# A change to a kernel

A Trainium2 kernel in raw Bass for eight cores. Each change is traced through the code before it is run; then its result is given, and at the end why.

## The inputs

From the reference program:

~~~python
kernel_name = 'mk_seq_preln_d1_jaxref_1024_e91f5b'
~~~

The reference program's inputs, by name, type and shape, before any split over the cores:

~~~text
L0_attn_x: float32 [8, 2048, 1024]
L0_attn_time_decay: float32 [1024]
L0_attn_time_first: float32 [1024]
L0_attn_time_mix_k: float32 [1, 1, 1024]
L0_attn_time_mix_v: float32 [1, 1, 1024]
L0_attn_time_mix_r: float32 [1, 1, 1024]
L0_attn_W_key: float32 [1024, 1024]
L0_attn_W_value: float32 [1024, 1024]
L0_attn_W_receptance: float32 [1024, 1024]
L0_attn_W_output: float32 [1024, 1024]
L0_ffn_router_w: float32 [1024, 16]
L0_ffn_router_bias: float32 [16]
L0_ffn_expert_gate_w: float32 [15, 1024, 512]
L0_ffn_expert_up_w: float32 [15, 1024, 512]
L0_ffn_expert_down_w: float32 [15, 512, 1024]
L0_ffn_conv_w: float32 [512, 1024, 3]
L0_ffn_shared_up_w: float32 [1024, 512]
L0_ffn_shared_down_w: float32 [512, 1024]
~~~

## The kernel

This version passes the check below. Parts that the changes do not touch are left out, as marked.

~~~python
import numpy as np
import concourse.bass as bass
import concourse.mybir as mybir
from concourse.bass_utils import run_bass_kernel_spmd
from contextlib import ExitStack
F32 = mybir.dt.float32
BF16 = mybir.dt.bfloat16
I32 = mybir.dt.int32
U32 = mybir.dt.uint32
AF = mybir.ActivationFunctionType
OP = mybir.AluOpType
AX = mybir.AxisListType
B, T, C = 8, 2048, 1024
CC = 8
NT = T // 128
NCH = 4
NE = 15
I = 512
ICC = 4
EPS = 1e-5
CAP = 320
NS = NE * CAP
PASSES = -(-T // CAP)
TOKTILES = [(o, min(128, CAP - o)) for o in range(0, CAP, 128)]
S_LAST = NCH - 1
NZ = -(-NS // 512)
class Done:
    def __init__(self, sem, ms, px):
        self.sem, self.ms, self.px, self.v = sem, ms, px, 0
    def __call__(self, inst, key=None):
        inst.then_inc(self.sem, 1)
        self.v += 1
        if key is not None:
            self.ms[self.px + ":" + key] = self.v
def build_one(ms, rec):
    nc = bass.Bass("TRN2", target_bir_lowering=False)
    def MS(key):
        return 1 if rec else ms[key]
    def dram(name, shape, dt=F32, kind="ExternalInput"):
        return nc.dram_tensor(name, shape, dt, kind=kind)
    x_d = dram("x", [T, C])
    wk_d, wv_d, wr_d, wo_d = (dram(n, [C, C]) for n in ("wk", "wv", "wr", "wo"))
    par_d = dram("par", [128, 40])
    cst_d = dram("cst", [128, 48])
    tri_d = dram("tri", [128, 256])
    gw_d = dram("gw", [NE, C, I])
    uw_d = dram("uw", [NE, C, I])
    dw_d = dram("dw", [NE, I, C])
    cw_d = dram("cw", [3, C, I])
    su_d = dram("su", [C, I])
    sd_d = dram("sd", [I, C])
    rw_d = dram("rw", [C, 16])
    x1_d = dram("x1_d", [T, C], F32, "Internal")
    ln2_d = dram("ln2_d", [T, C], BF16, "Internal")
    xg_d = dram("xg_d", [NS + T, C], BF16, "Internal")
    yr_d = dram("yr_d", [NS + T, C], F32, "Internal")
    out_d = dram("out", [T, C], F32, "ExternalOutput")
    BASE = 16512
    pos = [BASE]
    def place(name, shape, dt, off=None):
        n = int(np.prod(shape[1:])) * (2 if dt == BF16 else 4)
        if off is None:
            off = pos[0]
            pos[0] += -(-n // 32) * 32
        return nc.alloc_sbuf_tensor_at(name, shape, dt, offset=off), off
    wqkv, o_a = place("wqkv", [128, 3, CC, C], BF16)
    wo, o_b = place("wo_sb", [128, CC, C], BF16)
    mix0, o_m0 = place("mix0", [128, 3, CC, 512], BF16)
    mix1, o_m1 = place("mix1", [128, 3, CC, 512], BF16)
    mix = [mix0, mix1]
    lnT, o_lt = place("lnT", [128, CC, 528], BF16)
    ln2T, o_l2 = place("ln2T", [128, CC, 512], BF16)
    yT0, o_y = place("yT0", [128, CC, 512], BF16)
    yT1, _ = place("yT1", [128, CC, 512], BF16)
    yT = [yT0, yT1]
    xr0, o_x = place("xr0", [128, C], F32)
    xr1, _ = place("xr1", [128, C], F32)
    xr = [xr0, xr1]
    lt1, _ = place("ln1tok1", [128, C], BF16)
    lt0, _ = place("ln1tok0", [128, C], BF16)
    ln1tok = [lt0, lt1]
    x1r0, o_x1 = place("x1r0", [128, C], F32)
    x1r1, _ = place("x1r1", [128, C], F32)
# ... lines 84 to 88 left out
    den, _ = place("den", [128, 512], F32)
    par, _ = place("par_sb", [128, 40], F32)
    cst, _ = place("cst_sb", [128, 48], F32)
    tri, _ = place("tri_sb", [128, 256], BF16)
    rwS, _ = place("rw_sb", [128, CC, 16], BF16)
    ewt, _ = place("ewt", [128, CC], F32)
    eut, _ = place("eut", [128, CC], F32)
    epst, _ = place("epst", [128, 1], F32)
    car, _ = place("car", [128, CC, 2], F32)
    st1 = [place(f"st1_{i}", [128, 8], F32)[0] for i in range(2)]
    st2 = [place(f"st2_{i}", [128, 8], F32)[0] for i in range(2)]
    lg, _ = place("lg", [128, 4, 16], F32)
    m8, _ = place("m8", [128, 4, 8], F32)
    i8, _ = place("i8", [128, 4, 8], U32)
    oh, _ = place("oh", [128, 4, 2, 16], F32)
    ohr, _ = place("ohr", [128, 4, 2, 16], F32)
    ohb, _ = place("ohb", [128, 4, 16], BF16)
    dl, _ = place("dl", [128, 4, 20], F32)
    rkf, _ = place("rkf", [128, 4, 16], F32)
    cnt, _ = place("cnt", [128, 16], F32)
    ssum, _ = place("ssum", [128, 4], F32)
    okt, _ = place("okt", [128, NT, 2], F32)
    kpt, _ = place("kpt", [128, NT, 2], F32)
    slt, _ = place("slt", [128, NT, 2], F32)
    ef, _ = place("ef", [128, NT, 2], F32)
    rk, _ = place("rk", [128, NT, 2], F32)
    wraw, _ = place("wraw", [128, NT, 2], F32)
    wm, _ = place("wm", [128, NT, 2], F32)
    idx, _ = place("idx", [128, 2, NT], I32)
    flg, _ = place("flg", [128, 1], F32)
    flg_i, _ = place("flg_i", [128, 1], I32)
    assert pos[0] <= 212863, pos[0]
    wsl = [place(f"wsl{j}", [128, 4096], BF16, o_a + 8192 * j)[0] for j in range(6)]
    wsl += [place(f"wsl{6 + j}", [128, 4096], BF16, o_m1 + 8192 * j)[0] for j in range(3)]
    xgT = [place(f"xgT{j}", [128, CC, CAP], BF16, o_b + 5120 * j)[0] for j in range(3)]
    cwS, _ = place("cwS", [128, 24, I], BF16, o_m0)
    suS, _ = place("suS", [128, CC, I], BF16, o_lt)
    sdS, _ = place("sdS", [128, ICC, C], BF16, o_l2)
    hS = [place(f"hS{j}", [128, ICC, 512], BF16, o_y + 4096 * j)[0] for j in range(4)]
    lnS = [place(f"lnS{j}", [128, CC, 528], BF16, o)[0] for j, o in enumerate((o_x, o_t))]
    sg = [place(f"sg{j}", [128, 512], F32, o_t + 8448 + 2048 * j)[0] for j in range(2)]
    ysb = [place(f"ysb{j}", [128, C], F32, o_x1 + 4096 * j)[0] for j in range(2)]
    hE = [place(f"hE{j}", [128, ICC, CAP], BF16, o_x1 + 8192 + 4096 * j)[0] for j in range(2)]
    fx = [place(f"fx{j}", [128, C], F32, o_a + 12288 * j)[0] for j in range(4)]
    fy = [[place(f"fy{j}_{c}", [128, C], F32, o_a + 12288 * j + 4096 * (c + 1))[0] for c in range(2)]
          for j in range(4)]
    U = lambda cc: par[:, cc:cc + 1]
    TM = lambda b, cc: par[:, 16 + 8 * b + cc:17 + 8 * b + cc]
    IOTA = cst[:, 0:16]
    RB = cst[:, 16:32]
    TOK = cst[:, 32:48]
    TRI = tri[:, 0:128]
    ONES = tri[:, 128:256]
    cur = lnT[:, :, 16:528]
    prev = lnT[:, :, 15:527]
    def slot_view(m):
        if m % 3 == 2:
            return wsl[m % 9].rearrange("p (k o) -> p k o", k=ICC)
        return wsl[m % 9].rearrange("p (k o) -> p k o", k=CC)
    def w_src(m):
        return (gw_d, uw_d, dw_d)[m % 3][m // 3].rearrange("(k p) o -> p k o", p=128)
    with ExitStack() as st:
        sem = lambda n: st.enter_context(nc.semaphore(n))
        ps = st.enter_context(nc.psum_tensor("ps", [128, 8, 512], F32))
        s_pe, s_dv, s_sc = sem("s_pe"), sem("s_dv"), sem("s_sc")
        s_par, s_rw = sem("s_par"), sem("s_rw")
        s_w = [[sem(f"s_w{b}{h}") for h in range(2)] for b in range(3)]
        s_wo = sem("s_wo")
        s_x = [sem(f"s_x{i}") for i in range(2)]
        s_x1l = [sem(f"s_x1l{i}") for i in range(2)]
        s_x1s = [sem(f"s_x1s{i}") for i in range(2)]
        s_lt = [sem(f"s_lt{i}") for i in range(4)]
        s_l2t = [sem(f"s_l2t{i}") for i in range(4)]
        s_l2s = [sem(f"s_l2s{i}") for i in range(4)]
        s_yc = [sem(f"s_yc{i}") for i in range(4)]
        s_scat = [sem(f"s_scat{i}") for i in range(4)]
        s_cw, s_su, s_sd = sem("s_cw"), sem("s_su"), sem("s_sd")
        s_ew = [sem(f"s_ew{i}") for i in range(9)]
        s_xgt = [sem(f"s_xgt{i}") for i in range(3)]
        s_ls = [sem(f"s_ls{i}") for i in range(2)]
        s_ys = [sem(f"s_ys{i}") for i in range(2)]
        s_fx = [sem(f"s_fx{i}") for i in range(4)]
        s_fy = [sem(f"s_fy{i}") for i in range(4)]
        s_out = [sem(f"s_out{i}") for i in range(4)]
        s_z = sem("s_z")
        s_fb = sem("s_fb")
        PE, DV, SC = Done(s_pe, ms, "t"), Done(s_dv, ms, "v"), Done(s_sc, ms, "s")
        blocks = [("S", 0), ("S", 1)] + [("E", e) for e in range(NE)] + [("S", 2), ("S", 3)]
        gu = {}
        for b in blocks:
            for ic in range(ICC):
                gu[(b, ic)] = len(gu)
        ftiles_after = {(("S", 3), 0): [0, 1], (("S", 3), 1): [2, 3], (("S", 3), 2): [4, 5],
                        (("S", 3), 3): list(range(6, 16))}
        def ytile(e, j):
            return e * len(TOKTILES) + j
        def slots(v, gs, first):
            n = gs.stop - gs.start
            tokb = TOK[:, gs].unsqueeze(2).broadcast_to([128, n, 2])
            DV(v.tensor_scalar(okt[:, gs, :], rk[:, gs, :], CAP - 0.5, None, OP.is_lt))
            if not first:
                v.wait_ge(s_dv, DV.v)
                DV(v.scalar_tensor_tensor(okt[:, gs, :], rk[:, gs, :], -0.5, okt[:, gs, :], OP.is_gt, OP.mult))
            DV(v.tensor_scalar(kpt[:, gs, :], ef[:, gs, :], NE - 0.5, None, OP.is_gt))
            DV(v.scalar_tensor_tensor(slt[:, gs, :], ef[:, gs, :], float(CAP), rk[:, gs, :], OP.mult, OP.add))
            v.wait_ge(s_dv, DV.v)
            DV(v.tensor_tensor(slt[:, gs, :], slt[:, gs, :], tokb, OP.subtract))
            if first:
                DV(v.tensor_tensor(wm[:, gs, :], kpt[:, gs, :], okt[:, gs, :], OP.max))
            DV(v.scalar_tensor_tensor(okt[:, gs, :], kpt[:, gs, :], 0.5, okt[:, gs, :], OP.is_lt, OP.mult))
            v.wait_ge(s_dv, DV.v)
            DV(v.tensor_tensor(slt[:, gs, :], slt[:, gs, :], okt[:, gs, :], OP.mult))
            DV(v.tensor_tensor(wm[:, gs, :], wraw[:, gs, :], wm[:, gs, :] if first else okt[:, gs, :], OP.mult))
            v.wait_ge(s_dv, DV.v)
            DV(v.tensor_tensor(idx[:, :, gs].rearrange("p c t -> p t c"), slt[:, gs, :], tokb, OP.add))
        blk = st.enter_context(nc.Block())
        @blk.tensor
        def _(t):
            def unit(s, d):
                n = 8 * s + d
                for b, key in enumerate(("k", "v", "r")):
                    if d % 4 == 0 and s == 0:
                        t.wait_ge(s_w[b][d // 4], 16)
                    if d == 0:
                        t.wait_ge(s_dv, MS(f"v:x{key}{s}"))
                    if n >= 2:
                        if b == 0:
                            t.wait_ge(s_sc, MS(f"s:e{n - 2}"))
                        elif b == 1:
                            t.wait_ge(s_dv, MS(f"v:ev{n - 2}"))
                        else:
                            t.wait_ge(s_dv, MS(f"v:y{n - 2}"))
                    for kc in range(CC):
                        mm = t.matmul(ps[:, 2 * b + n % 2, :], wqkv[:, b, kc, 128 * d:128 * (d + 1)],
                                      mix[s % 2][:, b, kc, :], start=(kc == 0), stop=(kc == CC - 1))
                    PE(mm, f"{key}{n}")
            def wo_tile(g):
                c, i = g // 4, g % 4
                if g == 0:
                    t.wait_ge(s_wo, 16)
                if i == 0:
                    t.wait_ge(s_dv, MS(f"v:y{8 * c + 7}"))
                    if c >= 1:
                        t.wait_ge(s_dv, MS(f"v:rkf{c - 1}"))
                else:
                    t.wait_ge(s_dv, MS(f"v:x1_{g - 1}"))
                for h in range(2):
                    for kc in range(CC):
                        mm = t.matmul(ps[:, 6 + h, :], yT[c % 2][:, kc, 128 * i:128 * (i + 1)],
                                      wo[:, kc, 512 * h:512 * (h + 1)], start=(kc == 0), stop=(kc == CC - 1))
                PE(mm, f"wo{g}")
            def logits(c):
                if c == 0:
                    t.wait_ge(s_rw, 16 * 3)
                t.wait_ge(s_dv, MS(f"v:x1_{4 * c + 3}"))
                for i in range(4):
                    t.wait_ge(s_l2t[i], 16 * (c + 1))
                    for kc in range(CC):
                        mm = t.matmul(ps[:, 6, 16 * i:16 * (i + 1)], ln2T[:, kc, 128 * i:128 * (i + 1)],
                                      rwS[:, kc, :], start=(kc == 0), stop=(kc == CC - 1))
                PE(mm, f"lg{c}")
            def ranks(c):
                t.wait_ge(s_dv, MS(f"v:oh{c}"))
                for i in range(4):
                    for j in range(i):
                        t.matmul(ps[:, 7, 16 * i:16 * (i + 1)], ONES, ohb[:, j, :], start=(j == 0), stop=False)
                    t.matmul(ps[:, 7, 16 * i:16 * (i + 1)], TRI, ohb[:, i, :], start=(i == 0), stop=True)
                for j in range(4):
                    mm = t.matmul(ps[:, 7, 64:80], ONES, ohb[:, j, :], start=(j == 0), stop=(j == 3))
                PE(mm, f"rk{c}")
            def gate_up(b, ic):
                n = gu[(b, ic)]
                kind, q = b
                pg, pu = 2 * (n % 3), 2 * (n % 3) + 1
# ... lines 263 to 266 left out
                elif n == 2:
                    t.wait_ge(s_dv, MS("v:y31"))
                else:
                    t.wait_ge(s_dv, MS(f"v:h{n - 3}"))
                osl = slice(128 * ic, 128 * (ic + 1))
                if kind == "S":
                    if ic == 0:
                        t.wait_ge(s_ls[q % 2], 16 * (q // 2 + 1))
                        if q == 0:
                            t.wait_ge(s_cw, 16 * 3)
                            t.wait_ge(s_dv, MS("v:halo_s"))
                    for kk in range(3):
                        for kc in range(CC):
                            mm = t.matmul(ps[:, pg, :], cwS[:, kk * CC + kc, osl],
                                          lnS[q % 2][:, kc, 14 + kk:526 + kk],
                                          start=(kk == 0 and kc == 0), stop=(kk == 2 and kc == CC - 1))
                    PE(mm, f"g{n}")
                    if q == 0 and ic == 0:
                        t.wait_ge(s_su, 16)
                    for kc in range(CC):
                        mm = t.matmul(ps[:, pu, :], suS[:, kc, osl], lnS[q % 2][:, kc, 16:528],
                                      start=(kc == 0), stop=(kc == CC - 1))
                    PE(mm, f"u{n}")
                else:
                    if ic == 0:
                        t.wait_ge(s_xgt[q % 3], 16 * (q // 3 + 1))
                    for j, (bank, key) in enumerate(((pg, "g"), (pu, "u"))):
                        m = 3 * q + j
                        if ic == 0:
                            t.wait_ge(s_ew[m % 9], 16 * (m // 9 + 1))
                        for kc in range(CC):
                            mm = t.matmul(ps[:, bank, 0:CAP], slot_view(m)[:, kc, osl], xgT[q % 3][:, kc, :],
                                          start=(kc == 0), stop=(kc == CC - 1))
                        PE(mm, f"{key}{n}")
            def down(e):
                m = 3 * e + 2
                t.wait_ge(s_ew[m % 9], 16 * (m // 9 + 1))
                t.wait_ge(s_dv, MS(f"v:h{gu[(('E', e), ICC - 1)]}"))
                for j, (o, w) in enumerate(TOKTILES):
                    q = ytile(e, j)
# ... lines 307 to 318 left out
            def final(g):
                c, i = g // 4, g % 4
                if g == 0:
                    t.wait_ge(s_sd, 16)
                    t.wait_ge(s_sc, MS(f"s:y{ytile(NE - 1, len(TOKTILES) - 1)}"))
                    t.wait_ge(s_dv, MS(f"v:yo{ytile(NE - 1, len(TOKTILES) - 1)}"))
                else:
                    t.wait_ge(s_dv, MS(f"v:fa{g - 1}"))
                t.wait_ge(s_dv, MS(f"v:h{gu[(('S', c), ICC - 1)]}"))
                for h in range(2):
                    for kc in range(ICC):
# ... lines 330 to 363 left out
        def _(v):
            def diff(s):
                if s >= 2:
                    v.wait_ge(s_pe, MS(f"t:r{8 * (s - 1) - 1}"))
                for i in range(4):
                    v.wait_ge(s_lt[i], 16 * (s + 1))
                DV(v.tensor_tensor(mix[s % 2][:, 2], cur, prev, OP.subtract), f"diff{s}")
            def mixadd(s, b):
                v.wait_ge(s_sc, MS(f"s:mx{s}_{b}"))
                DV(v.tensor_tensor(mix[s % 2][:, b], mix[s % 2][:, b], prev, OP.add), f"x{'kvr'[b]}{s}")
                if b == 2 and s < S_LAST:
                    v.wait_ge(s_dv, DV.v)
                    DV(v.tensor_copy(lnT[:, :, 15:16], lnT[:, :, 527:528]), f"halo{s}")
            def y(n):
                s, d = n // 8, n % 8
                if n == 8:
                    v.wait_ge(s_z, 16 * NZ)
                if d == 0 and s >= 2:
                    v.wait_ge(s_pe, MS(f"t:wo{4 * (s - 2) + 3}"))
                v.wait_ge(s_sc, MS(f"s:rec{n}"))
                v.wait_ge(s_dv, MS(f"v:num{n}"))
                DV(v.tensor_tensor(yT[s % 2][:, d, :], evb[n % 2][:], ps[:, 4 + n % 2, :], OP.mult), f"y{n}")
            def wkv(n):
                d = n % 8
                e_, ev_ = eb[n % 2], evb[n % 2]
                decay = ewt[:, d:d + 1].broadcast_to([128, 512])
                v.wait_ge(s_dv, DV.v)
                DV(v.tensor_copy(PQ[:, :, 0:1], car[:, d, :].unsqueeze(2)), f"ci{n}")
                v.wait_ge(s_sc, MS(f"s:e{n}"))
                v.wait_ge(s_pe, MS(f"t:v{n}"))
                DV(v.tensor_tensor(ev_[:], e_[:], ps[:, 2 + n % 2, :], OP.mult), f"ev{n}")
                DV(v.tensor_tensor_scan(PQ[:, 1, 1:513], decay, e_[:], car[:, d, 1:2], OP.mult, OP.add), f"Q{n}")
                if n >= 1:
                    y(n - 1)
                v.wait_ge(s_dv, MS(f"v:Q{n}"))
                DV(v.scalar_tensor_tensor(den[:], e_[:], eut[:, d:d + 1], PQ[:, 1, 0:512], OP.mult, OP.add), f"den{n}")
                v.wait_ge(s_dv, MS(f"v:ev{n}"))
                DV(v.tensor_tensor_scan(PQ[:, 0, 1:513], decay, ev_[:], car[:, d, 0:1], OP.mult, OP.add), f"P{n}")
                v.wait_ge(s_sc, MS(f"s:E{n}"))
                v.wait_ge(s_dv, MS(f"v:den{n}"))
                DV(v.scalar_tensor_tensor(ps[:, 4 + n % 2, :], ps[:, 4 + n % 2, :], 1.0, den[:], OP.add, OP.mult), f"D{n}")
                v.wait_ge(s_dv, MS(f"v:P{n}"))
                DV(v.scalar_tensor_tensor(ev_[:], ev_[:], eut[:, d:d + 1], PQ[:, 0, 0:512], OP.mult, OP.add), f"num{n}")
                DV(v.tensor_copy(car[:, d, :].unsqueeze(2), PQ[:, :, 512:513]), f"co{n}")
            def x1add(g):
                v.wait_ge(s_pe, MS(f"t:wo{g}"))
                v.wait_ge(s_x1l[g % 2], 16 * (g // 2 + 1))
                DV(v.tensor_tensor(x1r[g % 2][:], x1r[g % 2][:], ps[:, 6:8, :].rearrange("p a b -> p (a b)"), OP.add),
                   f"x1_{g}")
            def ln2norm(g):
                c, i = g // 4, g % 4
                v.wait_ge(s_sc, MS(f"s:rs2_{g}"))
                if c >= 1:
                    v.wait_ge(s_scat[i], 32 * c)
                    v.wait_ge(s_yc[i], 16 * c)
                    v.wait_ge(s_l2t[i], 16 * c)
                    v.wait_ge(s_l2s[i], 16 * c)
                DV(v.tensor_scalar(ln2tok[i][:], x1r[g % 2][:], st2[g % 2][:, 1:2], st2[g % 2][:, 4:5], OP.add, OP.mult),
                   f"ln2n{g}")
            def top2(c):
                gs = slice(4 * c, 4 * c + 4)
                v.wait_ge(s_pe, MS(f"t:lg{c}"))
                DV(v.tensor_tensor(lg[:], ps[:, 6, 0:64].rearrange("p (a b) -> p a b", a=4),
                                   RB.unsqueeze(1).broadcast_to([128, 4, 16]), OP.add), f"lgev{c}")
                v.wait_ge(s_dv, DV.v)
                for i in range(4):
# ... lines 430 to 437 left out
                v.wait_ge(s_dv, DV.v - 2)
                DV(v.tensor_copy(ef[:, gs, :], i8[:, :, 0:2]))
                v.wait_ge(s_dv, DV.v)
                for i in range(2):
                    DV(v.tensor_tensor(oh[:, :, i, :], ef[:, gs, i:i + 1].broadcast_to([128, 4, 16]),
                                       IOTA.unsqueeze(1).broadcast_to([128, 4, 16]), OP.is_equal))
                v.wait_ge(s_dv, DV.v)
                DV(v.tensor_tensor(ohb[:], oh[:, :, 0, :], oh[:, :, 1, :], OP.add), f"oh{c}")
            def place_rows(c):
                gs = slice(4 * c, 4 * c + 4)
                v.wait_ge(s_pe, MS(f"t:rk{c}"))
                v.wait_ge(s_dv, DV.v)
                DV(v.tensor_tensor(rkf[:], ps[:, 7, 0:64].rearrange("p (a b) -> p a b", a=4),
                                   cnt[:].unsqueeze(1).broadcast_to([128, 4, 16]), OP.add))
                v.wait_ge(s_dv, DV.v)
                DV(v.tensor_tensor(cnt[:], cnt[:], ps[:, 7, 64:80], OP.add), f"rkf{c}")
                for i in range(2):
                    DV(v.tensor_tensor(ohr[:, :, i, :], oh[:, :, i, :], rkf[:], OP.mult))
                v.wait_ge(s_sc, MS(f"s:rex{c}"))
                DV(v.tensor_reduce(ssum[:], dl[:, :, 0:16], AX.X, OP.add))
                v.wait_ge(s_dv, DV.v - 1)
                DV(v.tensor_reduce(rk[:, gs, :], ohr[:], AX.X, OP.add))
                v.wait_ge(s_dv, DV.v - 1)
                DV(v.scalar_tensor_tensor(ssum[:].unsqueeze(2), ssum[:].unsqueeze(2), 1e-6, dl[:, :, 16:17], OP.mult, OP.add))
                v.wait_ge(s_dv, DV.v)
                DV(v.tensor_scalar(ssum[:], ssum[:], 1.0, None, OP.add))
                v.wait_ge(s_dv, DV.v)
                DV(v.reciprocal(wraw[:, gs, 0:1], ssum[:].unsqueeze(2)))
                v.wait_ge(s_dv, DV.v)
                DV(v.tensor_tensor(wraw[:, gs, 1:2], wraw[:, gs, 0:1], dl[:, :, 16:17], OP.mult), f"wr{c}")
                slots(v, gs, True)
                DV.ms[f"v:idx{c}"] = DV.v
            def hmul(b, ic):
                n = gu[(b, ic)]
                kind, q = b
                v.wait_ge(s_sc, MS(f"s:si{n}"))
                v.wait_ge(s_pe, MS(f"t:u{n}"))
                pu = 2 * (n % 3) + 1
                if kind == "S":
                    if n == 0:
                        v.wait_ge(s_pe, MS("t:wo15"))
                    DV(v.tensor_tensor(hS[q][:, ic, :], sg[n % 2][:], ps[:, pu, :], OP.mult), f"h{n}")
                else:
                    if ic == 0 and q >= 2:
                        v.wait_ge(s_pe, MS(f"t:d{ytile(q - 2, len(TOKTILES) - 1)}_1"))
                    DV(v.tensor_tensor(hE[q % 2][:, ic, :], sg[n % 2][:, 0:CAP], ps[:, pu, 0:CAP], OP.mult), f"h{n}")
            def yout(e):
                for j, (o, w) in enumerate(TOKTILES):
                    q = ytile(e, j)
                    v.wait_ge(s_pe, MS(f"t:d{q}_1"))
                    if q >= 2:
                        v.wait_ge(s_ys[q % 2], 16 * (q // 2))
                    DV(v.tensor_copy(ysb[q % 2][0:w, 512:1024], ps[0:w, 7, :]), f"yo{q}")
            def final(g):
                f = g % 4
                v.wait_ge(s_pe, MS(f"t:f{g}"))
                v.wait_ge(s_fx[f], 16 * (g // 4 + 1))
                DV(v.tensor_tensor(fx[f][:], fx[f][:], ps[:, 6:8, :].rearrange("p a b -> p (a b)"), OP.add), f"fa{g}")
                v.wait_ge(s_fy[f], 32 * (g // 4 + 1))
                for c in range(2):
                    v.wait_ge(s_dv, DV.v)
                    DV(v.scalar_tensor_tensor(fx[f][:], fy[f][c][:], wm[:, g, c:c + 1], fx[f][:], OP.mult, OP.add), f"o{g}")
            DV(v.memset(epst[:], EPS), "eps")
            DV(v.memset(yT[1][:], 0.0), "zero")
# ... lines 502 to 543 left out
            v.wait_ge(s_dv, DV.v)
            DV(v.tensor_reduce(flg[:], cnt[:, 0:NE], AX.X, OP.max))
            v.wait_ge(s_dv, DV.v)
            DV(v.tensor_copy(flg_i[:], flg[:]), "flag")
            hmul(("S", 0), 3)
            late = None
            for b in blocks[1:]:
                for ic in range(ICC):
                    hmul(b, ic)
                    if ic == 1 and late is not None:
                        yout(late)
                        late = None
                    for g in ftiles_after.get((b, ic), []):
                        final(g)
                if b[0] == "E":
                    late = b[1]
        @blk.scalar
        def _(s_):
            def ln_stats(src, scr, junk):
                SC(s_.activation(junk, src, AF.Copy, accum_out=scr[:, 0:1]))
                s_.wait_ge(s_sc, SC.v)
                SC(s_.activation(scr[:, 1:2], scr[:, 0:1], AF.Copy, scale=-1.0 / C))
                s_.wait_ge(s_sc, SC.v)
                SC(s_.activation(junk, src, AF.Square, bias=scr[:, 1:2], accum_out=scr[:, 2:3]))
                s_.wait_ge(s_sc, SC.v)
                SC(s_.activation(scr[:, 3:4], scr[:, 2:3], AF.Ln, scale=1.0 / C, bias=epst[:]))
                s_.wait_ge(s_sc, SC.v)
                SC(s_.activation(scr[:, 4:5], scr[:, 3:4], AF.Exp, scale=-0.5))
            def ln1(g):
                s_.wait_ge(s_x[g % 2], 16 * (g // 2 + 1))
                if g >= 2:
                    s_.wait_ge(s_lt[(g - 2) % 4], 16 * ((g - 2) // 4 + 1))
                scr = st1[g % 2]
                ln_stats(xr[g % 2][:], scr, ln1tok[g % 2][:])
                s_.wait_ge(s_sc, SC.v)
                SC(s_.activation(scr[:, 5:6], scr[:, 1:2], AF.Copy, scale=scr[:, 4:5]))
                s_.wait_ge(s_sc, SC.v)
                SC(s_.activation(ln1tok[g % 2][:], xr[g % 2][:], AF.Identity, scale=scr[:, 4:5], bias=scr[:, 5:6]),
                   f"ln1n{g}")
            def ln2(g):
                s_.wait_ge(s_dv, MS(f"v:x1_{g}"))
                if g % 4 == 0:
                    gl = 4 * (g // 4 + 2) + 2
                    if gl < NT:
                        s_.wait_ge(s_lt[2], 16 * (gl // 4 + 1))
                ln_stats(x1r[g % 2][:], st2[g % 2], ln1tok[0][:])
                SC.ms[f"s:rs2_{g}"] = SC.v
            def mixes(s, k0, k1):
                s_.wait_ge(s_dv, MS(f"v:diff{s}"))
                for k in range(k0, k1):
                    b, cc = k // CC, k % CC
                    if b == 2:
                        s_.wait_ge(s_sc, SC.v - 1)
                    SC(s_.activation(mix[s % 2][:, b, cc, :], mix[s % 2][:, 2, cc, :], AF.Copy, scale=TM(b, cc)))
                    if cc == CC - 1:
                        SC.ms[f"s:mx{s}_{b}"] = SC.v
            def ex(n):
                if n >= 2:
                    s_.wait_ge(s_dv, MS(f"v:den{n - 2}"))
                s_.wait_ge(s_pe, MS(f"t:k{n}"))
                SC(s_.activation(eb[n % 2][:], ps[:, n % 2, :], AF.Exp), f"e{n}")
                s_.wait_ge(s_pe, MS(f"t:r{n}"))
                SC(s_.activation(ps[:, 4 + n % 2, :], ps[:, 4 + n % 2, :], AF.Exp, scale=-1.0), f"E{n}")
            def rec_(n):
                s_.wait_ge(s_dv, MS(f"v:D{n}"))
                SC(s_.activation(ps[:, 4 + n % 2, :], ps[:, 4 + n % 2, :], AF.Ln))
                s_.wait_ge(s_sc, SC.v)
                SC(s_.activation(ps[:, 4 + n % 2, :], ps[:, 4 + n % 2, :], AF.Exp, scale=-1.0), f"rec{n}")
            def rex(c):
                s_.wait_ge(s_dv, MS(f"v:dl{c}"))
                SC(s_.activation(dl[:, :, 0:17], dl[:, :, 0:17], AF.Exp), f"rex{c}")
            def silu(b, ic):
                n = gu[(b, ic)]
                s_.wait_ge(s_pe, MS(f"t:g{n}"))
                if n >= 2:
                    s_.wait_ge(s_dv, MS(f"v:h{n - 2}"))
                w = 512 if b[0] == "S" else CAP
                SC(s_.activation(sg[n % 2][:, 0:w], ps[:, 2 * (n % 3), 0:w], AF.Silu), f"si{n}")
            def yout(e):
                for j, (o, w) in enumerate(TOKTILES):
                    q = ytile(e, j)
                    s_.wait_ge(s_pe, MS(f"t:d{q}_0"))
                    if q >= 2:
                        s_.wait_ge(s_ys[q % 2], 16 * (q // 2))
                    SC(s_.activation(ysb[q % 2][0:w, 0:512], ps[0:w, 6, :], AF.Copy), f"y{q}")
            s_.wait_ge(s_par, 16)
            SC(s_.activation(ewt[:], par[:, 8:16], AF.Exp))
# ... lines 631 to 659 left out
            silu(("S", 0), 1)
            rex(3)
            silu(("S", 0), 2)
            silu(("S", 0), 3)
            late = None
            for b in blocks[1:]:
                for ic in range(ICC):
                    silu(b, ic)
                    if ic == 1 and late is not None:
                        yout(late)
                        late = None
                if b[0] == "E":
                    late = b[1]
        @blk.gpsimd
        def _(g_):
            def scatter(c):
                for i in range(4):
                    g = 4 * c + i
                    g_.wait_ge(s_dv, MS(f"v:ln2n{g}"))
                    g_.dma_start(yr_d[NS + 128 * g:NS + 128 * (g + 1), :], ln2tok[i][:]).then_inc(s_yc[i], 16)
                g_.wait_ge(s_dv, MS(f"v:idx{c}"))
                for i in range(4):
                    g = 4 * c + i
                    for k in range(2):
                        g_.indirect_dma_start(xg_d[:], bass.IndirectOffsetOnAxis(ap=idx[:, k, g:g + 1], axis=0),
                                              ln2tok[i][:], None).then_inc(s_scat[i], 16)
            def expert_w(m):
                e, j = m // 3, m % 3
                if m >= 9:
                    p = m - 9
                    if j == 2:
                        g_.wait_ge(s_pe, MS(f"t:d{ytile(p // 3, len(TOKTILES) - 1)}_1"))
                    else:
                        g_.wait_ge(s_pe, MS(f"t:{'gu'[j]}{gu[(('E', p // 3), ICC - 1)]}"))
                g_.dma_start(slot_view(m), w_src(m)).then_inc(s_ew[m % 9], 16)
            g_.dma_start(par[:], par_d[:]).then_inc(s_par, 16)
            for h in range(2):
                for b, wd in enumerate((wk_d, wv_d, wr_d)):
                    g_.dma_start(wqkv[:, b, :, 512 * h:512 * (h + 1)],
                                 wd.rearrange("(k p) d -> p k d", p=128)[:, :, 512 * h:512 * (h + 1)]
                                 ).then_inc(s_w[b][h], 16)
            g_.dma_start(wo[:], wo_d.rearrange("(k p) d -> p k d", p=128)).then_inc(s_wo, 16)
            g_.dma_start(cst[:], cst_d[:]).then_inc(s_rw, 16)
            g_.dma_start(tri[:], tri_d[:]).then_inc(s_rw, 16)
            g_.dma_start(rwS[:], rw_d.rearrange("(k p) o -> p k o", p=128)).then_inc(s_rw, 16)
            g_.wait_ge(s_dv, MS("v:zero"))
            for r0 in range(0, NS, 512):
                n = min(512, NS - r0)
                g_.dma_start(xg_d[r0:r0 + n, :].rearrange("(p a) c -> p a c", a=4),
                             yT[1][0:n // 4].rearrange("p a c -> p (a c)").rearrange("p (a c) -> p a c", a=4)
                             ).then_inc(s_z, 16)
            g_.wait_ge(s_z, 16 * NZ)
            scatter(0)
            g_.wait_ge(s_dv, MS("v:xr3"))
            g_.dma_start(suS[:], su_d.rearrange("(k p) o -> p k o", p=128)).then_inc(s_su, 16)
            g_.wait_ge(s_pe, MS("t:r23"))
            for kk in range(3):
                g_.dma_start(cwS[:, CC * kk:CC * (kk + 1), :], cw_d[kk].rearrange("(k p) o -> p k o", p=128)
                             ).then_inc(s_cw, 16)
            scatter(1)
            scatter(2)
            g_.wait_ge(s_pe, MS("t:r31"))
            for m in range(3):
                expert_w(m)
            scatter(3)
            for m in range(3, 9):
                expert_w(m)
            g_.wait_ge(s_pe, MS("t:lg3"))
            g_.dma_start(sdS[:], sd_d.rearrange("(k p) o -> p k o", p=128)).then_inc(s_sd, 16)
            for m in range(9, 3 * NE):
                expert_w(m)
            for j in range(2):
                g_.wait_ge(s_ys[j], 16 * ((NE * len(TOKTILES) + 1 - j) // 2))
            for i in range(4):
                g_.wait_ge(s_yc[i], 16 * NCH)
            for g in range(NT):
                f = g % 4
                if g >= 4:
                    g_.wait_ge(s_out[f], 16 * (g // 4))
                for k in range(2):
                    g_.indirect_dma_start(fy[f][k][:], None, yr_d[:],
                                          bass.IndirectOffsetOnAxis(ap=idx[:, k, g:g + 1], axis=0)
                                          ).then_inc(s_fy[f], 16)
        @blk.sync
        def _(sy):
            def ld_x(g):
                if g >= 2:
                    sy.wait_ge(s_sc, MS(f"s:ln1n{g - 2}"))
                sy.dma_start(xr[g % 2][:], x_d[128 * g:128 * (g + 1), :]).then_inc(s_x[g % 2], 16)
            def tr1(g):
                c, i = g // 4, g % 4
                sy.wait_ge(s_sc, MS(f"s:ln1n{g}"))
                if i == 0:
                    sy.wait_ge(s_dv, MS(f"v:halo{c - 1}" if c else "v:halo"))
                sy.dma_start_transpose(lnT[:, :, 16 + 128 * i:144 + 128 * i], ln1tok[g % 2][:]).then_inc(s_lt[i], 16)
            def ld_x1(g):
                if g >= 2:
                    sy.wait_ge(s_x1s[g % 2], 16 * (g // 2))
                    sy.wait_ge(s_dv, MS(f"v:ln2n{g - 2}"))
                sy.dma_start(x1r[g % 2][:], x_d[128 * g:128 * (g + 1), :]).then_inc(s_x1l[g % 2], 16)
            def st_x1(g):
                sy.wait_ge(s_dv, MS(f"v:x1_{g}"))
                sy.dma_start(x1_d[128 * g:128 * (g + 1), :], x1r[g % 2][:]).then_inc(s_x1s[g % 2], 16)
            def tr2(g):
                c, i = g // 4, g % 4
                sy.wait_ge(s_dv, MS(f"v:ln2n{g}"))
                if c >= 1 and i == 0:
                    sy.wait_ge(s_pe, MS(f"t:lg{c - 1}"))
                sy.dma_start_transpose(ln2T[:, :, 128 * i:128 * (i + 1)], ln2tok[i][:]).then_inc(s_l2t[i], 16)
                sy.dma_start(ln2_d[128 * g:128 * (g + 1), :], ln2tok[i][:]).then_inc(s_l2s[i], 16)
            def ld_ls(q):
                t0 = 512 * q
                for i in range(4):
                    sy.wait_ge(s_l2s[i], 16 * (q + 1))
                if q >= 2:
                    sy.wait_ge(s_pe, MS(f"t:u{gu[(('S', q - 2), ICC - 1)]}"))
                if q == 0:
                    sy.wait_ge(s_dv, MS("v:halo_s"))
                    sy.dma_start_transpose(lnS[0][:, :, 16:528], ln2_d[0:512, :]).then_inc(s_ls[0], 16)
                else:
                    sy.dma_start_transpose(lnS[q % 2][:, :, 0:528], ln2_d[t0 - 16:t0 + 512, :]).then_inc(s_ls[q % 2], 16)
            def ld_xg(e):
                if e >= 3:
                    sy.wait_ge(s_pe, MS(f"t:u{gu[(('E', e - 3), ICC - 1)]}"))
                sy.dma_start_transpose(xgT[e % 3][:], xg_d[CAP * e:CAP * (e + 1), :]).then_inc(s_xgt[e % 3], 16)
            def st_y(e):
                for j, (o, w) in enumerate(TOKTILES):
                    q = ytile(e, j)
                    sy.wait_ge(s_sc, MS(f"s:y{q}"))
                    sy.wait_ge(s_dv, MS(f"v:yo{q}"))
                    sy.dma_start(yr_d[CAP * e + o:CAP * e + o + w, :], ysb[q % 2][0:w, :]).then_inc(s_ys[q % 2], 16)
            def ld_fx(g):
                f = g % 4
                if g >= 4:
                    sy.wait_ge(s_out[f], 16 * (g // 4))
                sy.dma_start(fx[f][:], x1_d[128 * g:128 * (g + 1), :]).then_inc(s_fx[f], 16)
# ... lines 796 to 845 left out
            sy.wait_ge(s_pe, MS("t:wo15"))
            for e in range(3):
                ld_xg(e)
            for e in range(NE):
                st_y(e)
                if e + 3 < NE:
                    ld_xg(e + 3)
                if e == 6:
                    ld_ls(2)
                    ld_ls(3)
                if e == NE - 2:
                    sy.wait_ge(s_pe, MS(f"t:d{ytile(NE - 3, len(TOKTILES) - 1)}_1"))
                    ld_fx(0)
                    ld_fx(1)
            sy.wait_ge(s_pe, MS(f"t:d{ytile(NE - 2, len(TOKTILES) - 1)}_1"))
            ld_fx(2)
            ld_fx(3)
            for g in range(NT):
                sy.wait_ge(s_dv, MS(f"v:o{g}"))
                sy.dma_start(out_d[128 * g:128 * (g + 1), :], fx[g % 4][:]).then_inc(s_out[g % 4], 16)
                if g + 4 < NT:
                    ld_fx(g + 4)
            for f in range(4):
                sy.wait_ge(s_out[f], 16 * 4)
    return nc
def build():
    ms = {}
    build_one(ms, True)
    return build_one(ms, False)
def make_in_maps(inputs):
    f32 = lambda k: np.asarray(inputs[k], np.float32)
    col = lambda a: a.reshape(CC, 128).T
    par = np.concatenate([col(f32("L0_attn_" + n)) for n in
                          ("time_first", "time_decay", "time_mix_k", "time_mix_v", "time_mix_r")], axis=1)
    iota = np.broadcast_to(np.arange(16, dtype=np.float32), (128, 16))
    rb = np.broadcast_to(f32("L0_ffn_router_bias").reshape(1, 16), (128, 16))
    tok = (NS + 128 * np.arange(16, dtype=np.float32)[None, :] + np.arange(128, dtype=np.float32)[:, None])
    tri = np.triu(np.ones((128, 128), np.float32), 1)
    cc = np.ascontiguousarray
    shared = {
        "wk": cc(f32("L0_attn_W_key").T),
        "wv": cc(f32("L0_attn_W_value").T),
        "wr": cc(f32("L0_attn_W_receptance").T),
        "wo": cc(f32("L0_attn_W_output").T),
        "par": cc(par),
        "cst": cc(np.concatenate([iota, rb, tok], axis=1).astype(np.float32)),
        "tri": cc(np.concatenate([tri, np.ones((128, 128), np.float32)], axis=1)),
        "gw": cc(f32("L0_ffn_expert_gate_w")),
        "uw": cc(f32("L0_ffn_expert_up_w")),
# ... lines 895 to 902 left out
def kernel(**inputs):
    nc = build()
    in_maps = make_in_maps(inputs)
    res = run_bass_kernel_spmd(nc, in_maps, core_ids=list(range(B)))
    return np.ascontiguousarray(
        np.stack([res.results[b]["out"] for b in range(B)], axis=0)).astype(np.float32)
~~~

## The check

Each version is built for the chip and then run in the instruction-level simulator with its race detector on. The run must end, and the outputs must be finite and agree with the reference within bounds. A version can fail by a data race, a semaphore race, a deadlock, NaN or inf, wrong values, a read of memory that it has not written, or a refusal by the build. The simulator fills memory that was never written with NaN and refuses most reads of bytes that still belong to an earlier tile.

## Change 1, to the kernel above

~~~diff
--- before.py
+++ after.py
@@ -132,6 +132,10 @@
     fx = [place(f"fx{j}", [128, C], F32, o_a + 12288 * j)[0] for j in range(4)]
     fy = [[place(f"fy{j}_{c}", [128, C], F32, o_a + 12288 * j + 4096 * (c + 1))[0] for c in range(2)]
           for j in range(4)]
+    fbs, _ = place("fbs", [128, ICC, 512], F32, o_a + 8192 * 3)
+    fby = [place(f"fby{j}", [128, C], F32, o_a + 8192 * 4 + 4096 * j)[0] for j in range(3)]
+    fbl, _ = place("fbl", [128, C], BF16, o_m1)
+    fbx = [place(f"fbx{j}", [128, C], F32, o_m1 + 2048 + 4096 * j)[0] for j in range(3)]
     U = lambda cc: par[:, cc:cc + 1]
     TM = lambda b, cc: par[:, 16 + 8 * b + cc:17 + 8 * b + cc]
     IOTA = cst[:, 0:16]
@@ -171,7 +175,7 @@
         s_fy = [sem(f"s_fy{i}") for i in range(4)]
         s_out = [sem(f"s_out{i}") for i in range(4)]
         s_z = sem("s_z")
-        s_fb = sem("s_fb")
+        s_fg, s_fs = sem("s_fg"), sem("s_fs")
         PE, DV, SC = Done(s_pe, ms, "t"), Done(s_dv, ms, "v"), Done(s_sc, ms, "s")
         blocks = [("S", 0), ("S", 1)] + [("E", e) for e in range(NE)] + [("S", 2), ("S", 3)]
         gu = {}
@@ -182,26 +186,28 @@
                         (("S", 3), 3): list(range(6, 16))}
         def ytile(e, j):
             return e * len(TOKTILES) + j
-        def slots(v, gs, first):
+        def slots(v, gs, first, settle):
             n = gs.stop - gs.start
             tokb = TOK[:, gs].unsqueeze(2).broadcast_to([128, n, 2])
             DV(v.tensor_scalar(okt[:, gs, :], rk[:, gs, :], CAP - 0.5, None, OP.is_lt))
             if not first:
-                v.wait_ge(s_dv, DV.v)
+                settle()
                 DV(v.scalar_tensor_tensor(okt[:, gs, :], rk[:, gs, :], -0.5, okt[:, gs, :], OP.is_gt, OP.mult))
             DV(v.tensor_scalar(kpt[:, gs, :], ef[:, gs, :], NE - 0.5, None, OP.is_gt))
             DV(v.scalar_tensor_tensor(slt[:, gs, :], ef[:, gs, :], float(CAP), rk[:, gs, :], OP.mult, OP.add))
-            v.wait_ge(s_dv, DV.v)
+            settle()
             DV(v.tensor_tensor(slt[:, gs, :], slt[:, gs, :], tokb, OP.subtract))
             if first:
                 DV(v.tensor_tensor(wm[:, gs, :], kpt[:, gs, :], okt[:, gs, :], OP.max))
+                settle()
             DV(v.scalar_tensor_tensor(okt[:, gs, :], kpt[:, gs, :], 0.5, okt[:, gs, :], OP.is_lt, OP.mult))
-            v.wait_ge(s_dv, DV.v)
+            settle()
             DV(v.tensor_tensor(slt[:, gs, :], slt[:, gs, :], okt[:, gs, :], OP.mult))
             DV(v.tensor_tensor(wm[:, gs, :], wraw[:, gs, :], wm[:, gs, :] if first else okt[:, gs, :], OP.mult))
-            v.wait_ge(s_dv, DV.v)
+            settle()
             DV(v.tensor_tensor(idx[:, :, gs].rearrange("p c t -> p t c"), slt[:, gs, :], tokb, OP.add))
-        blk = st.enter_context(nc.Block())
+        main = ExitStack()
+        blk = main.enter_context(nc.Block())
         @blk.tensor
         def _(t):
             def unit(s, d):
@@ -465,7 +471,7 @@
                 DV(v.reciprocal(wraw[:, gs, 0:1], ssum[:].unsqueeze(2)))
                 v.wait_ge(s_dv, DV.v)
                 DV(v.tensor_tensor(wraw[:, gs, 1:2], wraw[:, gs, 0:1], dl[:, :, 16:17], OP.mult), f"wr{c}")
-                slots(v, gs, True)
+                slots(v, gs, True, lambda: v.wait_ge(s_dv, DV.v))
                 DV.ms[f"v:idx{c}"] = DV.v
             def hmul(b, ic):
                 n = gu[(b, ic)]
@@ -867,6 +873,72 @@
                     ld_fx(g + 4)
             for f in range(4):
                 sy.wait_ge(s_out[f], 16 * 4)
+        main.close()
+        def landed(eng, s_dma, n):
+            eng.wait_ge(s_dma, 16 * n)
+            eng.sem_clear(s_dma)
+            nc.all_engine_barrier()
+        everyone = slice(0, NT)
+        most = nc.values_load(flg_i[0:1, 0:1])
+        with nc.If(most > CAP):
+            with nc.Fori(0, PASSES - 1):
+                nc.all_engine_barrier()
+                nc.vector.tensor_scalar(rk[:], rk[:], float(-CAP), None, OP.add)
+                nc.all_engine_barrier()
+                slots(nc.vector, everyone, False, nc.all_engine_barrier)
+                nc.all_engine_barrier()
+                for g in range(NT):
+                    nc.gpsimd.dma_start(fbl[:], ln2_d[128 * g:128 * (g + 1), :]).then_inc(s_fg, 16)
+                    landed(nc.gpsimd, s_fg, 1)
+                    for k in range(2):
+                        nc.gpsimd.indirect_dma_start(
+                            xg_d[:], bass.IndirectOffsetOnAxis(ap=idx[:, k, g:g + 1], axis=0),
+                            fbl[:], None).then_inc(s_fg, 16)
+                        landed(nc.gpsimd, s_fg, 1)
+                for e in range(NE):
+                    for j in range(3):
+                        nc.gpsimd.dma_start(slot_view(j), w_src(3 * e + j)).then_inc(s_fg, 16)
+                    nc.sync.dma_start_transpose(xgT[0][:], xg_d[CAP * e:CAP * (e + 1), :]).then_inc(s_fs, 16)
+                    landed(nc.sync, s_fs, 1)
+                    landed(nc.gpsimd, s_fg, 3)
+                    for ic in range(ICC):
+                        for j in range(2):
+                            for kc in range(CC):
+                                nc.tensor.matmul(ps[:, 4 * j + ic, 0:CAP],
+                                                 slot_view(j)[:, kc, 128 * ic:128 * (ic + 1)], xgT[0][:, kc, :],
+                                                 start=(kc == 0), stop=(kc == CC - 1))
+                    nc.all_engine_barrier()
+                    nc.scalar.activation(fbs[:, :, 0:CAP], ps[:, 0:4, 0:CAP], AF.Silu)
+                    nc.all_engine_barrier()
+                    nc.vector.tensor_tensor(hE[0][:], fbs[:, :, 0:CAP], ps[:, 4:8, 0:CAP], OP.mult)
+                    nc.all_engine_barrier()
+                    for j, (o, w) in enumerate(TOKTILES):
+                        for h in range(2):
+                            for kc in range(ICC):
+                                nc.tensor.matmul(ps[0:w, 2 * j + h, :], hE[0][:, kc, o:o + w],
+                                                 slot_view(2)[:, kc, 512 * h:512 * (h + 1)],
+                                                 start=(kc == 0), stop=(kc == ICC - 1))
+                    nc.all_engine_barrier()
+                    for j, (o, w) in enumerate(TOKTILES):
+                        nc.vector.tensor_copy(fby[j][0:w, :], ps[0:w, 2 * j:2 * j + 2, :].rearrange("p a b -> p (a b)"))
+                    nc.all_engine_barrier()
+                    for j, (o, w) in enumerate(TOKTILES):
+                        nc.sync.dma_start(yr_d[CAP * e + o:CAP * e + o + w, :], fby[j][0:w, :]).then_inc(s_fs, 16)
+                    landed(nc.sync, s_fs, len(TOKTILES))
+                for g in range(NT):
+                    rows = slice(128 * g, 128 * (g + 1))
+                    nc.gpsimd.dma_start(fbx[0][:], out_d[rows, :]).then_inc(s_fg, 16)
+                    for k in range(2):
+                        nc.gpsimd.indirect_dma_start(
+                            fbx[1 + k][:], None, yr_d[:],
+                            bass.IndirectOffsetOnAxis(ap=idx[:, k, g:g + 1], axis=0)).then_inc(s_fg, 16)
+                    landed(nc.gpsimd, s_fg, 3)
+                    for k in range(2):
+                        nc.vector.scalar_tensor_tensor(fbx[0][:], fbx[1 + k][:], wm[:, g, k:k + 1], fbx[0][:],
+                                                       OP.mult, OP.add)
+                        nc.all_engine_barrier()
+                    nc.sync.dma_start(out_d[rows, :], fbx[0][:]).then_inc(s_fs, 16)
+                    landed(nc.sync, s_fs, 1)
     return nc
 def build():
     ms = {}
~~~

### Trace

1. The diff, hunk by hunk.
- Hunk 1 adds SBUF aliases `fbs` (`o_a + 8192 * 3`), `fby[0..2]` (`o_a + 8192 * 4 + 4096 * j`), `fbl` (`o_m1`), `fbx[0..2]` (`o_m1 + 2048 + 4096 * j`).
- Hunk 2 replaces `s_fb` by `s_fg`, `s_fs`.
- Hunk 3 gives `slots` a `settle` callback, adds one `settle()` after the `wm` max, and opens the `Block` in a stack `main`.
- Hunk 4 passes `lambda: v.wait_ge(s_dv, DV.v)` from `place_rows`.
- Hunk 5 closes the block, loads `flg_i` into `most`, and adds `If(most > CAP)` around `Fori(0, PASSES - 1)`. It touches `rk`, `okt`, `kpt`, `slt`, `wm`, `idx`, `xg_d`, `yr_d`, `out_d`, `wsl[0..2]`, `xgT[0]`, `hE[0]`, PSUM banks 0 to 7.

2. Placement, bytes per partition. `wqkv` is 3·8·1024·2 = 49152.
- `wsl[0..2]` hold 0 to 24576, `fbs` (4·512·4 = 8192) 24576 to 32768, `fby` 32768 to 45056: disjoint, inside 49152.
- From `o_m1`, `fbl` holds 0 to 2048, `fbx` 2048 to 14336, inside the 24576 of `mix1`.
- All four give an explicit `off`, so `pos[0]` is unchanged.

3. Semaphores. No printed line uses `s_fb`. A use in the omitted lines 796 to 845 cannot be seen. The count grows by one, from about 65 to 66 against the 256 on the core, of which some are reserved.

4. Main path through `slots`, `first=True`. The lambda is evaluated at call time, so it waits on the current `DV.v` as before. The one new wait lies between `tensor_tensor(wm, kpt, okt, OP.max)`, which reads `okt`, and the `scalar_tensor_tensor` that overwrites `okt`. Can it hang? It waits for a count that the preceding Vector instruction produces itself. No increment is added, so all `MS` values stay the same.

5. `values_load(flg_i[0:1, 0:1])`. The writer is `DV(v.tensor_copy(flg_i[:], flg[:]), "flag")`, under the same name, int32, in mid-kernel. Is the load ordered after it on each engine? No printed line waits on `v:flag`. The chains through `s_dv` are:
- Tensor waits `v:h{n - 3}` and `v:fa{g - 1}`, counts above the flag's.
- Scalar's `silu` waits `v:h{n - 2}` up to n = 75, after the flag, which precedes h3.
- Sync waits `v:o{g}`.
- GpSimd waits `s_out[f]`, raised by a store issued after `v:o{g}`.
- Vector waits `s_dv >= DV.v` in `final`.
The Trainium skill, page "PSUM — Partial Sum Buffer", states that the VectorE queue is strict FIFO and that engine-attached increments fire on completion, so a later count covers the copy. Every engine has observed the write.

6. Is the branch taken? `flg` is the max of `cnt[:, 0:NE]`, the per-expert totals added in `place_rows` from `ps[:, 7, 64:80]`. 2048·2 = 4096 assignments over 16 router columns average 256; `CAP` is 320. In the old version, `okt = rk < CAP - 0.5` zeroes `wm` for any rank of 320 or more in router columns 0 to 14, dropping that expert's output. Since that version matches the reference, overflow is likely absent or slight. Slight overflow on one of eight cores is not excluded, so the body is traced as if run.

7. Entry to the body. Sync ends with `sy.wait_ge(s_out[f], 16 * 4)`, so all 16 stores have landed before it reaches the first `nc.all_engine_barrier()`. The `fy` gathers were awaited by Vector on `s_fy`, the `yr_d` stores by GpSimd on `s_ys`, `s_yc`. These aliases are therefore free when the body writes `wsl[0..2]`, `fbs`, `fby`.

8. Index arithmetic. `PASSES` = ceil(2048/320) = 7, so 6 trips.
- Trip 1: rank 325 becomes 5, `okt` = 1, slot `e·320 + 5`, `wm = wraw`. Rank 100 becomes −220, `okt` = 0, `idx` = `TOK` = 4800 + token, `wm` = 0.
- Trip 3 serves ranks 960 to 1279; trip 6 serves 1920 to 2239, covering 2047.
- Column 15 (`kpt` = 1) gets `okt` = 0 and `wm` = 0, so it is not added twice.
- The largest row is 4800 + 2047 = 6847, below `NS + T` = 6848.
Rows 4800 upward of `yr_d` were written by `scatter` (`s_yc`), so the zero weight multiplies finite data. Rows of `xg_d` below 4800 were zeroed through `s_z`.

9. Hazards inside `slots`, `first=False`. Between barriers the groups are: `okt`; then `okt`, `kpt`, `slt`; then `slt -= tokb` with `okt` from `kpt`; then `slt *= okt` with `wm`; then `idx`. No group reads what another member writes. Order between groups rests on `nc.all_engine_barrier` completing earlier engine work; the Trainium skill does not say how this barrier is built. `DV` adds 9 increments of `s_dv` per trip, and nothing in the body waits on `s_dv`.

10. `s_fg`, `s_fs`. `landed` waits for 16·n, clears on the same engine, then barriers.
- Scatter loop, g = 0 to 15: one DMA, `s_fg` 0→16→0, three times per g.
- Expert loop: three weight DMAs 0→48, one transpose `s_fs` 0→16. The barrier inside `landed(nc.sync, ...)` passes while weights may be in flight, but nothing reads them before `landed(nc.gpsimd, s_fg, 3)`.
- Stores: `len(TOKTILES)` = 3, wait 48. Final loop: 48, then 16.
Can a partial count meet a wait? The Trainium skill, page "DMA: Bandwidth & Descriptors", warns of this for shared semaphores; here each wait is for the full sum of all DMAs in flight, and the clear follows that wait.

11. Operands. Casting loads (`w_src` fp32 into bf16 slots) and indirect DMAs are on GpSimd; the transpose is on Sync, one stream. Gate uses banks 0 to 3, up banks 4 to 7, 320 columns, one group per bank with `start` at kc = 0. Silu reads a 4-bank pattern inside 2048 elements. The multiply has one PSUM input and writes bf16 to SBUF. Down tiles (0,128), (128,128), (256,64) use banks 0 to 5; the copy reads only `0:w`, the partitions written. `fbs[:, :, 0:CAP]`, `fby[j][0:w]`, `fbl`, `fbx` are each written under their names before the read.

12. Final loop. `out_d[rows]` is read into `fbx[0]`, updated twice with a barrier after each update, and stored; `landed(nc.sync, s_fs, 1)` precedes the next load into `fbx[0]`. The two scatters per g may share a fallback row, and `landed` separates them.

13. Weighing. No fault is certain on any schedule. The main path gains one satisfiable wait. The riskiest new access always executed is the load of `flg_i`, closed by waits such as `sy.wait_ge(s_dv, MS(f"v:o{g}"))`. The body is probably skipped and is consistent if run. What remains is possible only: the builder refusing `If`, `Fori`, `values_load` or `sem_clear` in this form, or a detector objection to the load or the clears. The forecast is a pass.

Verdict before the run: it passes the check (chance of passing: 62 in 100).

### Result

The version failed with a semaphore race.

~~~text
SemaphoreRace: Pool (I-7375) drains, which waits for semaphore $170  to reach 16, the software DGE's count for the DMAs it queued on it, but the semaphore is at 0 after being decremented or cleared by Pool (I-7366) without a dma_reset: on hardware Pool is still waiting (dma_reset the semaphore before clearing it).
~~~

## Trying a fix

The message says that Pool's drain I-7375 still waits for semaphore $170 to reach 16, the count that the software DGE keeps for DMAs queued on it, after Pool's clear I-7366 put it back to 0. The value 16 fits the first `landed(nc.gpsimd, s_fg, 1)`: the load of `fbl` adds 16, `eng.wait_ge(s_dma, 16 * n)` passes, `eng.sem_clear(s_dma)` writes 0, and `nc.all_engine_barrier()` then drains Pool. The clear resets the semaphore but not the generator's own count. Step 10 followed only the semaphore. A `dma_reset` over that one semaphore's number is needed after the wait and before the clear. Placed in `landed`, it covers every `s_fg` clear, including those after 3 DMAs. `s_fs` is cleared by Sync, whose DMAs do not use the software DGE.

~~~diff
--- before.py
+++ after.py
@@ -877,4 +877,6 @@
         def landed(eng, s_dma, n):
             eng.wait_ge(s_dma, 16 * n)
+            if s_dma is s_fg:
+                eng.dma_reset(range(s_dma.num, s_dma.num + 1))
             eng.sem_clear(s_dma)
             nc.all_engine_barrier()
~~~

The wait comes first, so no DMA on `s_fg` is in flight at the reset. The generator's count and the semaphore then both restart from 0, and the next drain has nothing stale to wait for. The range holds only the number of `s_fg`, so no other semaphore's count is touched. The risk is the attribute that gives this number, which no printed line shows, or a later fault in the body that this one hid. Chance of passing: 66 in 100.

The patched version passed the check.

The run confirms that a `dma_reset` between the wait and the clear meets the detector's demand and that the body then passes; the patched version was not run on a chip. It is a cure and gives up no part of the change. That `nc.all_engine_barrier()` "then drains Pool" is an inference: no printed line shows how the barrier is built. `s_fs` passed with its plain clear, so no other printed place needs mending.

## Why change 1 failed

The deciding rule comes from the message: a Pool drain waits until a semaphore reaches the software DGE's own count for the DMAs queued on it, and a clear without a `dma_reset` leaves that count standing. The Trainium skill, page "DMA: Bandwidth & Descriptors", assigns DMAs issued from GpSimd to the software DGE. Before the change no printed line cleared a semaphore, so count and semaphore could not part. On hardware, by the message, Pool would keep waiting.

The trace in hindsight. Step 10 closed on "the clear follows that wait". It tested only explicit waits and treated `s_fg` and `s_fs` alike. It assumed that nothing else holds a count on a cleared semaphore, although step 9 admitted that the barrier's construction was unknown.

The printed code gave the cue: `s_fg` is fed only by `nc.gpsimd` DMAs, a barrier directly follows its clear, and no printed line of the earlier kernel clears any semaphore. Step 13 listed an objection to "the clears" only as possible.

Step 13's "The body is probably skipped" is likely false: the only printed `sem_clear` is reached inside `nc.If(most > CAP)`. Step 6 had inferred little overflow from a pass within bounds. Step 13's "is consistent if run" is false, because the body holds the clear without a `dma_reset`, and its "No fault is certain on any schedule" falls with it once the body runs. The patched version changes only that point and passes.

Step 3 miscounted: the semaphores go from 71 to 72, not 65 to 66, which is harmless. If the barrier drains Pool, step 10's statement that the barrier inside `landed(nc.sync, ...)` passes while weights may be in flight is false too: the drain would wait for the count of the three weight DMAs. That is harmless, since nothing relied on it.

To carry over. When a change clears a semaphore that GpSimd-issued DMAs increment, check that a `dma_reset` of it precedes the `sem_clear`. A full `wait_ge` before the clear does not satisfy a later Pool drain, such as the one a following barrier likely issues.
